# A change to a kernel

A Trainium2 kernel in raw Bass. Each change is traced through the code before it is run; then its result is given, and at the end why.

## The inputs

The reference program's inputs, by name, type and shape:

~~~text
L0_attn_x: float32 [1, 2048, 128]
L0_attn_W_in_o: float32 [128, 512]
L0_attn_b_in_o: float32 [512]
L0_attn_W_out_o: float32 [256, 128]
L0_attn_b_out_o: float32 [128]
L0_attn_W_in_i: float32 [256, 512]
L0_attn_conv_w: float32 [256, 4]
L0_attn_conv_b: float32 [256]
L0_attn_W_xp: float32 [256, 160]
L0_attn_W_dt: float32 [128, 256]
L0_attn_b_dt: float32 [256]
L0_attn_A_log: float32 [256, 16]
L0_attn_D_skip: float32 [256]
L0_attn_W_out_i: float32 [256, 256]
L0_ffn_ln1_w: float32 [128]
L0_ffn_ln1_b: float32 [128]
L0_ffn_q_w: float32 [128, 128]
L0_ffn_q_b: float32 [128]
L0_ffn_k_w: float32 [128, 128]
L0_ffn_k_b: float32 [128]
L0_ffn_v_w: float32 [128, 128]
L0_ffn_v_b: float32 [128]
L0_ffn_o_w: float32 [128, 128]
L0_ffn_o_b: float32 [128]
L0_ffn_ln2_w: float32 [128]
L0_ffn_ln2_b: float32 [128]
L0_ffn_router_w: float32 [128, 16]
L0_ffn_fc1_w: float32 [16, 128, 512]
L0_ffn_fc1_b: float32 [16, 512]
L0_ffn_fc2_w: float32 [16, 512, 128]
L0_ffn_fc2_b: float32 [16, 128]
L1_attn_Wq: float32 [128, 128]
L1_attn_Wk: float32 [128, 128]
L1_attn_Wv: float32 [128, 128]
L1_attn_Wo: float32 [128, 128]
L1_ffn_router_w: float32 [8, 128]
L1_ffn_experts_bias: float32 [8]
L1_ffn_w1: float32 [8, 128, 256]
L1_ffn_w3: float32 [8, 128, 256]
L1_ffn_w2: float32 [8, 256, 128]
L1_ffn_sw1: float32 [1, 128, 256]
L1_ffn_sw3: float32 [1, 128, 256]
L1_ffn_sw2: float32 [1, 256, 128]
~~~

## The kernel

This version passes the check below. Parts that the changes do not touch are left out, as marked.

~~~python
from contextlib import ExitStack
import concourse.bass as bass
from concourse import mybir
ALU = mybir.AluOpType
ACT = mybir.ActivationFunctionType
AX = mybir.AxisListType
F32 = mybir.dt.float32
BF16 = mybir.dt.bfloat16
I32 = mybir.dt.int32
P = 128
T = 2048
D = 128
NT = T // P
CW = 512
NC = T // CW
DI = 256
NM = DI // P
NS = 16
HALF = T // 2
EPS = 1e-5
NEG = -3.0e38
NH = 16
HD = D // NH
SCORE_SCALE = HD ** -0.5
ROWS = 9 * HD
E0, F0, CAP = 16, 512, 2 * (T // 16)
E1, F1 = 8, 256
SLOTS = E0 * CAP
def ds(i, n):
    return bass.ds(i * n, n)
def program(nc, a, out):
    with ExitStack() as ctx:
        ctx.enter_context(nc.allow_non_contiguous_dma(reason="small per-channel vectors"))
        def sb(name, shape, dt=F32):
            return ctx.enter_context(nc.sbuf_tensor(name, shape, dt))
        def sem(name):
            return ctx.enter_context(nc.semaphore(name))
        arena = sb("arena", [P, 18, T])
        extra = sb("extra", [P, 4112])
        psum_a = ctx.enter_context(nc.psum_tensor("psum_a", [P, T], F32))
        psum_b = ctx.enter_context(nc.psum_tensor("psum_b", [P, T], F32))
        psum_ab = [psum_a, psum_b]
        def slot(i):
            return arena[:, i, :]
        def pair(i):
            return arena[:, i:i + 2, :]
        def tiled(ap):
            return ap.rearrange("p (t d) -> p t d", d=D)
        ident = sb("ident", [P, P])
        ident_bf = sb("ident_bf", [P, P], BF16)
# ... lines 51 to 53 left out
        mask_q = sb("mask_q", [P, P], BF16)
# ... lines 55 to 81 left out
        NCONST = 9
# ... lines 83 to 85 left out
        NORMS = ["ln_a", "ln_b", "ln_b1", "ln_b2", "ln_c", "ln_d"]
        tile_stats, tile_aggr, var_ready, std_ready, rstd_ready, tile_normed = (
            sem(n) for n in ("tile_stats", "tile_aggr", "var_ready", "std_ready", "rstd_ready", "tile_normed"))
        def normed(name):
            return NC * (NORMS.index(name) + 1)
        def turn_normed(e, name, xn, filled):
            for c in range(NC):
                e.wait_ge(tile_normed, normed(name) - NC + c + 1)
                for t in range(4 * c, 4 * c + 4):
                    i = e.transpose(psum_a[:, t * P:(t + 1) * P], xn[:, t * P:(t + 1) * P], ident[:, :])
                i.then_inc(filled, 1)
        def read_turned(e, xT, filled, read):
            for c in range(NC):
                e.wait_ge(filled, c + 1)
                e.activation(xT[:, c * CW:(c + 1) * CW], psum_a[:, c * CW:(c + 1) * CW], ACT.Copy).then_inc(read, 1)
        counts = {"dve": 0, "act": 0, "pool": 0}
        def dve_link(e, ins):
            counts["dve"] += 1
            ins.then_inc(dve_step, 1)
            e.wait_ge(dve_step, counts["dve"])
        def act_link(e, ins):
            counts["act"] += 1
            ins.then_inc(act_step, 1)
            e.wait_ge(act_step, counts["act"])
        def pool_link(e, ins):
            counts["pool"] += 1
            ins.then_inc(pool_step, 1)
            e.wait_ge(pool_step, counts["pool"])
# ... lines 114 to 138 left out
        def norm_act(e, name):
            e.wait_ge(var_ready, NORMS.index(name) + 1)
            e.activation(spread[:, :], spread[:, :], ACT.Sqrt).then_inc(std_ready, 1)
# ... lines 142 to 201 left out
        MAMBA_LOADS = 13
        def row_of(v):
            return v.rearrange("(a n) -> a n", a=1).to_broadcast([P, v.shape[0]])
# ... lines 205 to 229 left out
        CONSTS = 12
        def mamba_pool(e):
# ... lines 232 to 235 left out
            e.tensor_tensor(tiled(x_tok), tiled(x_tok), b_out_row.unsqueeze(1).to_broadcast([P, NT, D]), ALU.add).then_inc(x_scaled, 1)
            def state(step, first=False):
                e.wait_ge(c_copied, step + 1)
                e.wait_ge(scan_done, 2 * step + 1)
                if not first:
                    e.wait_ge(y_added, 2 * step - 1)
                e.tensor_tensor(hc[:, 0, :], hs[:, 0, :], c_copy, ALU.mult).then_inc(hc0_done, 1)
# ... lines 243 to 245 left out
        def mamba_pe(e):
            e.wait_ge(consts_ready, CONSTS)
            e.wait_ge(mamba_weights_loaded, 16 * MAMBA_LOADS)
            def piece(n, emit, free=None):
                if n >= 2:
                    e.wait_ge(piece_freed, n - 1)
                emit(psum_ab[n % 2]).then_inc(piece_filled, 1)
            def transposes(ps):
                for t in range(NT):
                    i = e.transpose(ps[:, t * P:(t + 1) * P], xn[:, t * P:(t + 1) * P], ident[:, :])
                return i
            def product(lhs, rhs, m=P):
                def emit(ps):
                    for c in range(NC):
                        for k in range(len(lhs)):
                            i = e.matmul(ps[0:m, c * CW:(c + 1) * CW], lhs[k], rhs[k][:, c * CW:(c + 1) * CW],
                                         start=(k == 0), stop=(k == len(lhs) - 1))
                    return i
                return emit
# ... lines 265 to 280 left out
            for h in range(2):
                if h:
                    e.wait_ge(yg_ready, h)
                cols = slice(h * HALF, (h + 1) * HALF)
                def spread_row(r, dst, done):
                    for c in range(2):
                        i = e.matmul(dst[:, c * CW:(c + 1) * CW], select[:, bass.ds(r, 1), :].rearrange("p a b -> p (a b)"),
                                     bc_parts[:, h * HALF + c * CW:h * HALF + (c + 1) * CW], start=True, stop=True)
                    i.then_inc(done, 1)
                def add_y(m, step, start, stop):
                    e.wait_ge((hc0_done, hc1_done)[m], step + 1)
                    for c in range(2):
                        i = e.matmul(psum_b[:, m * HALF + c * CW:m * HALF + (c + 1) * CW], ident[:, :],
                                     hc[:, m, c * CW:(c + 1) * CW], start=start, stop=stop, skip_group_check=True)
                    i.then_inc(y_added, 1)
# ... lines 296 to 301 left out
                spread_row(NS, psum_a[:, HALF:T], c_spread)
                def state(n, first=False, ahead=True):
                    step = h * NS + n
                    e.wait_ge(hc1_done, step + 1)
                    e.wait_ge(c_copied, step + 1)
                    spread_row(NS + n + 1, psum_a[:, HALF:T], c_spread)
                    if ahead:
                        e.wait_ge(dBu_done, step + 2)
                        spread_row(n + 2, psum_a[:, 0:HALF], b_spread)
                    for m in range(NM):
                        add_y(m, step, first, False)
# ... lines 313 to 318 left out
                for m in range(NM):
                    add_y(m, h * NS + NS - 1, False, True)
            def out_tokens(ps):
                for t in range(NT):
                    for k in range(NM):
                        i = e.matmul(ps[:, t * P:(t + 1) * P], out_i[:, k, t * P:(t + 1) * P], w_out_o[:, k, :],
                                     start=(k == 0), stop=(k == NM - 1))
                return i
# ... lines 327 to 331 left out
        def mamba_act(e):
# ... lines 333 to 335 left out
            def read(n, dst, func, bias=None, m=P):
                e.wait_ge(piece_filled, n + 1)
                if bias is None:
                    e.activation(dst, psum_ab[n % 2][0:m, :], func).then_inc(piece_freed, 1)
                else:
                    e.activation(dst, psum_ab[n % 2][0:m, :], func, bias=bias).then_inc(piece_freed, 1)
# ... lines 342 to 366 left out
            e.wait_ge(a_ready, 1)
            def decay(h, n, b, first=False):
                if not first:
                    e.wait_ge(scan_done, 2 * (h * NS + n) - 2)
                for m in range(NM):
                    e.activation(dA[b][:, m, :], delta[:, m, h * HALF:(h + 1) * HALF], ACT.Exp,
                                 scale=a_neg[:, m, bass.ds(n, 1)]).then_inc(dA_ready, 1)
            def copy_c(step, first=False):
                e.wait_ge(c_spread, step + 1)
                if not first:
                    e.wait_ge(hc0_done, step)
                e.activation(c_copy, psum_a[:, HALF:T], ACT.Copy).then_inc(c_copied, 1)
# ... lines 379 to 388 left out
        def mamba_dve(e):
# ... lines 390 to 423 left out
            for h in range(2):
                cols = slice(h * HALF, (h + 1) * HALF)
                def weighted_input(n, b):
                    e.wait_ge(b_spread, h * NS + n + 1)
                    e.tensor_tensor(dBu[b], du[:, :, cols], psum_a[:, 0:HALF].unsqueeze(1).to_broadcast([P, NM, HALF]),
                                    ALU.mult).then_inc(dBu_done, 1)
                def state(n, b, first=False, last=False):
                    step = h * NS + n
                    e.wait_ge(dBu_done, step + 1)
                    if not first:
                        e.wait_ge(hc0_done, step)
                        e.wait_ge(hc1_done, step)
                    for m in range(NM):
                        e.wait_ge(dA_ready, 2 * step + m + 1)
                        start = 0.0 if h == 0 else carry[:, m, bass.ds(n, 1)]
                        e.tensor_tensor_scan(hs[:, m, :], dA[b][:, m, :], dBu[b][:, m, :], start, ALU.mult, ALU.add).then_inc(scan_done, 1)
                    if not last:
                        weighted_input(n + 1, 1 - b)
                    e.wait_ge(scan_done, 2 * step + 2)
                    if h == 0:
                        e.tensor_copy(carry[:, :, bass.ds(n, 1)], hs[:, :, HALF - 1:HALF])
                    e.wait_ge(c_copied, step + 1)
                    if not first:
                        e.wait_ge(y_added, 2 * step)
                    e.tensor_tensor(hc[:, 1, :], hs[:, 1, :], psum_a[:, HALF:T], ALU.mult).then_inc(hc1_done, 1)
# ... lines 449 to 466 left out
            e.wait_ge(piece_filled, 16)
            e.wait_ge(x_scaled, 1)
            e.tensor_tensor(x1, psum_ab[15 % 2][:, :], x_tok, ALU.add).then_inc(x1_ready, 1)
            e.wait_ge(x1_ready, 1)
        QT = NT
        GROUPS = []
        for c in range(NC):
            for j in range(0, 4 * c, 2):
                GROUPS.append((c, [(j, CW, 0, 0), (j + 1, CW, CW, 0)]))
            if c == 0:
                GROUPS += [(0, [(0, CW, 0, P), (1, CW, CW, 2 * P)]), (0, [(2, CW, 0, 3 * P), (3, CW, CW, 4 * P)])]
            else:
                GROUPS += [(c, [(4 * c, 4 * P, 0, P), (4 * c + 1, 3 * P, CW, P)]),
                           (c, [(4 * c + 2, 2 * P, 0, P), (4 * c + 3, P, 2 * P, P)])]
        NG = len(GROUPS)
        NP = NG // 2
        LAST = [max(g for g in range(NG) if GROUPS[g][0] == c) for c in range(NC)]
        FIRST = [min(g for g in range(NG) if GROUPS[g][0] == c) for c in range(NC)]
        MAX_PIECES = [(i, c) for i in range(QT) for c in range(i // 4 + 1)]
        NB = 3
        AHEAD_MAX = 16
        def step_order(turns, maxima=True, early=True, scores=True):
            order = []
            queue = [("max", n, 1) for n in range(AHEAD_MAX, len(MAX_PIECES))] if maxima else []
            found = len(queue)
            queue += [("max", n, 2) for n in range(AHEAD_MAX)] if early else []
            if maxima:
                queue.insert(min(found + 3, len(queue)), ("maxrow", 0, 1))
            for t in range(NG):
                g = t + 2
                if g < NG or scores:
                    order.append(("scores", g % NG, g // NG))
                share = 2 if t < NG - 2 else 1 if t == NG - 2 else 0
                order += queue[0:share]
                del queue[0:share]
                if t % 2:
                    order.append(("context", t // 2, 0))
                    for c in range(NC - 1):
                        if turns and t // 2 == LAST[c] // 2 + 1:
                            order.append(("turn", c, 0))
            return order + queue + ([("turn", NC - 1, 0)] if turns else [])
        def ring_of(order):
            return [x for x in order if x[0] in ("max", "maxrow", "turn", "skip")]
        ORDERS = [step_order(turns=False), step_order(turns=True)]
        ORDERS[1] += [("skip", 0, 0)] * (-(len(ring_of(ORDERS[0])) + len(ring_of(ORDERS[1]))) % NB)
        RINGS = [ring_of(order) for order in ORDERS]
        PAIR = sum(len(ring) for ring in RINGS)
        PAIRS = NH // 2
        LAST_ORDERS = [step_order(turns=False, early=False), step_order(turns=True, maxima=False, early=False, scores=False)]
        LAST_RINGS = [ring_of(order) for order in LAST_ORDERS]
        FIRST_RING = ([("max", n, 1) for n in range(len(MAX_PIECES))] + [("max", n, 2) for n in range(3)] + [("maxrow", 0, 1)]
                      + [("max", n, 2) for n in range(3, AHEAD_MAX)])
        AHEAD = NB + -len(FIRST_RING) % NB
        START = AHEAD + len(FIRST_RING)
        def is_last(pair):
            return isinstance(pair, int) and pair == PAIRS - 1
        def order_of(pair, b):
            return (LAST_ORDERS if is_last(pair) else ORDERS)[b]
        def rings_of(pair):
            return LAST_RINGS if is_last(pair) else RINGS
        def first_piece(pair, b):
            return START + pair * PAIR + b * len(rings_of(pair)[0])
        def phase(pair, b):
            return (START + b * len(rings_of(pair)[0])) % NB
        def turned(pair, c):
            return first_piece(pair, 1) + rings_of(pair)[1].index(("turn", c, 0)) + 1
        class Attention:
            pass
        def attention(L, x_in, norm, w_cols, wt_raw):
# ... lines 536 to 541 left out
            s.parts_stored = sem(f"att{L}_parts_stored")
            s.ring_filled = sem(f"att{L}_ring_filled")
            s.ring_freed = sem(f"att{L}_ring_freed")
            s.scores_filled = sem(f"att{L}_scores_filled")
            s.exp_done = sem(f"att{L}_exp_done")
# ... lines 547 to 564 left out
            s.q_dram = nc.dram_tensor(f"q_parts{L}", [NH, 3, HD, T], BF16).ap()
            s.k_dram = nc.dram_tensor(f"k_parts{L}", [NH, 5, HD, T], BF16).ap()
            s.m_dram = nc.dram_tensor(f"max_rows{L}", [2, 3 * QT, P], BF16).ap()
# ... lines 568 to 588 left out
        def ring(n):
            return psum_b[:, (n % NB) * CW:(n % NB + 1) * CW]
        context_bank = psum_b[:, NB * CW:(NB + 1) * CW]
        def ones_column(b):
            return b * (HD + 1) + HD
        def att_sync(e, s):
# ... lines 595 to 602 left out
            e.wait_ge(s.ones_set, 1)
            def load(q, k, h, b, done):
                for r in range(3):
                    e.dma_start(q[24 * r:24 * r + 24, b, :],
                                s.q_dram[bass.ds(h, 1), :, :, :].rearrange("a i d t -> (a i d) t")).then_inc(done, 16)
                    e.dma_start(k[24 * r:24 * r + 24, b, :],
                                s.k_dram[bass.ds(h, 1), r:r + 3, :, :].rearrange("a i d t -> (a i d) t")).then_inc(done, 16)
            def maxrow(h, b):
                e.wait_ge(s.maxrow_turned, h + 1)
                e.dma_start(s.m_dram[b, :, :], s.mrow[:, b, :]).then_inc(s.maxrow_stored, 16)
                e.wait_ge(s.maxrow_stored, 16 * (h + 1))
                e.dma_start(s.eq[ROWS:ROWS + 3, b, :], s.m_dram[b, :, :].rearrange("(i t) p -> i (t p)", i=3)).then_inc(s.maxrow_loaded[b], 16)
            def step(h, b, load_max=True):
                e.wait_ge(s.context_done, NP * h + 2)
                load(s.eq, s.ek, h + 1, 1 - b, s.e_loaded[1 - b])
                maxrow(h + 1, 1 - b)
                if load_max:
                    load(s.mq, s.mk, h + 3, 1 - b, s.m_loaded[1 - b])
            load(s.mq, s.mk, 0, 0, s.m_loaded[0])
            load(s.mq, s.mk, 1, 1, s.m_loaded[1])
            load(s.eq, s.ek, 0, 0, s.e_loaded[0])
            maxrow(0, 0)
            load(s.mq, s.mk, 2, 0, s.m_loaded[0])
            with e.Fori(0, NH // 2 - 2) as i:
                step(2 * i, 0)
# ... lines 628 to 630 left out
        def att_pool(e, s):
            e.wait_ge(s.xT_read, NC)
            e.memset(s.ek[64:ROWS + 3, :, :], 1.0).then_inc(s.ones_set, 1)
            e.wait_ge(s.ones_set, 1)
            e.memset(s.vs[:, :, :, :], 0.0).then_inc(s.staging_set, 1)
# ... lines 636 to 639 left out
            def stage(h, b):
                e.tensor_copy(s.vs[:, b, :, ones_column(b) - HD:ones_column(b)], tiled(s.v)[:, :, bass.ds(h * HD, HD)]).then_inc(s.value_staged, 1)
            def later(h, b):
                e.wait_ge(s.context_done, NP * (h - 1) + 2)
                stage(h, b)
# ... lines 645 to 649 left out
        def att_pe(e, s):
            if s.wt_raw is not None:
                e.wait_ge(tile_normed, normed(s.norm) - NC + 1)
                for i in range(4):
# ... lines 654 to 657 left out
            for n in range(2):
                for c in range(NC):
                    if n == 0:
                        e.wait_ge(s.xT_read, c + 1)
                    i = e.matmul(psum_ab[1 - n][:, c * CW:(c + 1) * CW], s.w[:, n, :], s.xT[:, c * CW:(c + 1) * CW], start=True, stop=True)
                i.then_inc(s.qkv_filled, 1)
            e.wait_ge(s.qkv_read, 1)
            for t in range(NT):
                i = e.matmul(psum_b[:, t * P:(t + 1) * P], s.xT[:, t * P:(t + 1) * P], s.w[:, 2, :], start=True, stop=True)
            i.then_inc(s.qkv_filled, 1)
            e.wait_ge(s.qkv_read, 3)
            e.sem_inc(s.ring_filled, AHEAD)
            e.sem_inc(s.context_done, 2)
            def ring_wait(at):
                e.wait_ge(s.ring_freed, at - NB + 1)
            def ring_piece(h, b, n, x):
                ps, kind, k = ring(n), x[0], x[1]
                if kind == "max":
                    i, c = MAX_PIECES[k]
                    width = min(CW, (i + 1) * P - c * CW)
                    diagonal = c == i // 4
                    m = e.matmul(ps[:, 0:width], s.mq[0:ROWS, b, i * P:(i + 1) * P], s.mk[0:ROWS, b, c * CW:c * CW + width],
                                 start=True, stop=not diagonal)
                    if diagonal:
                        m = e.matmul(ps[:, width - P:width], ident_bf[:, :], mask_q[:, :], start=False, stop=True)
                else:
                    e.wait_ge(s.maxrow_split, h + 1)
                    m = e.transpose(ps[:, 0:64].bitcast(BF16), s.mparts[:, :], ident_bf[:, :])
                m.then_inc(s.ring_filled, 1)
            def scores_group(h, b, g):
                c, blocks = GROUPS[g]
                e.wait_ge(s.exp_done, NG * h + g + 1)
                for j, width, at, masked in blocks:
                    ps = psum_a[:, (g % 2) * HALF + at:(g % 2) * HALF + at + width]
                    m = e.matmul(ps, s.ek[0:ROWS + 3, b, j * P:(j + 1) * P], s.eq[0:ROWS + 3, b, (c + 1) * CW - width:(c + 1) * CW],
                                 start=True, stop=not masked)
                    if masked:
                        m = e.matmul(ps[:, 0:masked], ident_bf[:, :], mask_k[:, CW - masked:CW], start=False, stop=True)
                m.then_inc(s.scores_filled, 1)
            def context(h, b, p):
                c = GROUPS[2 * p][0]
                e.wait_ge(s.exp_done, NG * h + 2 * p + 4)
                if 2 * p == FIRST[c]:
                    e.wait_ge(s.context_read, NC * h + c + 1)
                for g in (2 * p, 2 * p + 1):
                    for j, width, at, masked in GROUPS[g][1]:
                        k = j % 4
                        m = e.matmul(context_bank[32 * k:32 * k + 32, CW - width:CW], s.vs[:, b, j, :], s.pt[:, g % 4, at:at + width],
                                     start=(j < 4), stop=(j >= 4 * c), skip_group_check=True)
                m.then_inc(s.context_done, 1)
            def turn(pair, c, n):
                e.wait_ge(s.context_read, NC * (2 * pair + 1) + c + 2)
                for t in range(4):
                    m = e.matmul(ring(n)[:, 32 * t:32 * t + 2 * (HD + 1)], s.oe[:, c, t * P:(t + 1) * P], sum_groups[:, :],
                                 start=True, stop=True)
                m.then_inc(s.ring_filled, 1)
            def step(pair, b):
                h, idx = 2 * pair + b, 0
                for kind, k, ahead in order_of(pair, b):
                    if kind == "scores":
                        if ahead and k == 0:
                            e.wait_ge(s.e_loaded[1 - b], 96 * (pair + b + 1))
                            e.wait_ge(s.maxrow_loaded[1 - b], 16 * (pair + b + 1))
                        scores_group(h + ahead, (b + ahead) % 2, k)
                    elif kind == "context":
                        if k == 0:
                            e.wait_ge(s.value_staged, h + 1)
                        context(h, b, k)
                    else:
                        if kind == "max" and ahead == 2 and k == 0:
                            e.wait_ge(s.m_loaded[b], 96 * (pair + 2))
                        ring_wait(first_piece(pair, b) + idx)
                        if kind == "skip":
                            e.wait_ge(s.ring_filled, first_piece(pair, b) + idx)
                            e.sem_inc(s.ring_filled, 1)
                        elif kind == "turn":
                            turn(pair, k, phase(pair, b) + idx)
                        else:
                            ring_piece(h + ahead, (b + ahead) % 2, phase(pair, b) + idx, (kind, k))
                        idx += 1
            e.wait_ge(s.m_loaded[0], 96)
            for n, (kind, k, ahead) in enumerate(FIRST_RING):
                if (kind, k, ahead) == ("max", 0, 2):
                    e.wait_ge(s.m_loaded[1], 96)
                ring_wait(AHEAD + n)
                ring_piece(ahead - 1, ahead - 1, AHEAD + n, (kind, k))
            e.wait_ge(s.e_loaded[0], 96)
            e.wait_ge(s.maxrow_loaded[0], 16)
            scores_group(0, 0, 0)
            scores_group(0, 0, 1)
            with e.Fori(0, PAIRS - 1) as i:
                step(i, 0)
                step(i, 1)
            step(PAIRS - 1, 0)
            step(PAIRS - 1, 1)
            e.wait_ge(s.ring_freed, turned(PAIRS - 1, NC - 1))
            for t in range(NT):
                i = e.transpose(psum_a[:, t * P:(t + 1) * P], s.ctx[:, t * P:(t + 1) * P], ident[:, :])
# ... lines 756 to 760 left out
        def att_act(e, s):
            if s.wt_raw is not None:
                e.wait_ge(s.weights_turned, 1)
                e.activation(s.w[:, :, :].rearrange("p a n -> p (a n)"), psum_b[:, 0:4 * P], ACT.Copy).then_inc(s.weights_read, 1)
            read_turned(e, s.xT, s.xT_filled, s.xT_read)
            for n, (scale, bias) in enumerate(((SCORE_SCALE, q_b_scaled), (1.0, k_b))):
                e.wait_ge(s.qkv_filled, n + 1)
                if s.L == 0:
                    e.activation(s.full[n], psum_ab[1 - n][:, :], ACT.Identity, scale=scale, bias=bias).then_inc(s.qkv_read, 1)
                else:
                    e.activation(s.full[n], psum_ab[1 - n][:, :], ACT.Copy, scale=scale).then_inc(s.qkv_read, 1)
            if s.L == 1:
                e.wait_ge(s.qkv_filled, 3)
                e.activation(s.v, psum_b[:, :], ACT.Copy).then_inc(s.qkv_read, 1)
            e.wait_ge(s.qkv_read, 3)
            e.sem_inc(s.exp_done, 2)
            e.sem_inc(s.context_read, 1)
            def read_context(pair, c):
                e.wait_ge(s.context_done, NP * (2 * pair) + LAST[c] // 2 + 3)
                e.wait_ge(s.ring_filled, turned(pair - 1, c))
                e.activation(s.oe[:, c, :], context_bank, ACT.Copy).then_inc(s.context_read, 1)
            def exp_group(h, g):
                width = sum(w for _, w, _, _ in GROUPS[g][1])
                e.wait_ge(s.scores_filled, NG * h + g + 1)
                e.wait_ge(s.context_done, NP * h + g // 2 + 1)
                e.activation(s.pt[:, g % 4, 0:width], psum_a[:, (g % 2) * HALF:(g % 2) * HALF + width], ACT.Exp).then_inc(s.exp_done, 1)
            def step(pair, b, last=False):
                for g in range(2, NG + 2):
                    if g < NG or not last:
                        exp_group(2 * pair + b + g // NG, g % NG)
                    if b == 0 and g - 2 in LAST:
                        read_context(pair, LAST.index(g - 2))
            exp_group(0, 0)
            exp_group(0, 1)
# ... lines 795 to 801 left out
        def att_dve(e, s, finish):
# ... lines 803 to 805 left out
                dve_link(e, e.tensor_tensor(s.rest, s.full[n], parts[:, 0, :], ALU.subtract))
                dve_link(e, e.tensor_copy(parts[:, 1, :], s.rest))
                e.tensor_tensor(parts[:, 2, :], s.rest, parts[:, 1, :], ALU.subtract).then_inc(s.qk_split, 1)
                e.wait_ge(s.qk_split, n + 1)
            if s.L == 0:
                e.wait_ge(s.qkv_filled, 3)
                e.tensor_tensor(tiled(s.v), tiled(psum_b[:, :]), v_b_row.unsqueeze(1).to_broadcast([P, NT, D]), ALU.add).then_inc(s.qkv_read, 1)
            e.wait_ge(s.qkv_read, 3)
            dve_link(e, e.memset(s.mpart, NEG))
            dve_link(e, e.memset(s.mparts, 0.0))
            e.sem_inc(s.ring_freed, AHEAD)
            def link(h, k, ins):
                ins.then_inc(s.split_step, 1)
                e.wait_ge(s.split_step, 4 * h + k + 1)
            def ring_read(pair, b, ps, number, x):
                h = 2 * pair + b + x[2]
                e.wait_ge(s.ring_filled, number + 1)
                if x[0] == "max":
                    i, c = MAX_PIECES[x[1]]
                    width = min(CW, (i + 1) * P - c * CW)
                    e.tensor_reduce(s.mpart[:, i, c:c + 1], ps[:, 0:width], AX.X, ALU.max).then_inc(s.ring_freed, 1)
                    if x[1] == len(MAX_PIECES) - 1:
                        e.wait_ge(s.ring_freed, number + 1)
                        link(h, 0, e.tensor_reduce(s.mneg, s.mpart, AX.X, ALU.max, negate=True))
                        link(h, 1, e.tensor_copy(s.mparts[:, 0:16], s.mneg))
                        link(h, 2, e.tensor_tensor(s.mrest, s.mneg, s.mparts[:, 0:16], ALU.subtract))
                        link(h, 3, e.tensor_copy(s.mparts[:, 16:32], s.mrest))
                        e.tensor_tensor(s.mparts[:, 32:48], s.mrest, s.mparts[:, 16:32], ALU.subtract).then_inc(s.maxrow_split, 1)
                elif x[0] == "maxrow":
                    e.tensor_copy(s.mrow[:, (b + 1) % 2, :], ps[0:48, 0:64].bitcast(BF16)).then_inc(s.maxrow_turned, 1)
                    e.wait_ge(s.maxrow_turned, h + 1)
                    e.sem_inc(s.ring_freed, 1)
                elif x[0] == "skip":
                    e.wait_ge(s.ring_freed, number)
                    e.sem_inc(s.ring_freed, 1)
                else:
                    c = x[1]
                    got = ps[:, 0:P].rearrange("p (t k) -> p t k", k=32)[:, :, 0:2 * (HD + 1)].rearrange("p t (g j) -> p t g j", g=2)
                    e.reciprocal(s.recip[:, c % 2, :, :], got[:, :, :, HD]).then_inc(s.recip_ready, 1)
                    e.wait_ge(s.recip_ready, NC * pair + c + 1)
                    e.tensor_tensor(tiled(s.ctx)[:, 4 * c:4 * c + 4, bass.ds(2 * pair * HD, 2 * HD)].rearrange("p t (g j) -> p t g j", g=2),
                                    got[:, :, :, 0:HD], s.recip[:, c % 2, :, :].unsqueeze(3).to_broadcast([P, 4, 2, HD]),
                                    ALU.mult).then_inc(s.ring_freed, 1)
            def add_context(pair, c):
                e.wait_ge(s.context_done, NP * (2 * pair + 1) + LAST[c] // 2 + 3)
                e.tensor_tensor(s.oe[:, c, :], s.oe[:, c, :], context_bank, ALU.add).then_inc(s.context_read, 1)
            def step(pair, b):
                idx = 0
                for x in order_of(pair, b):
                    if x[0] == "context" and b == 1 and 2 * x[1] + 1 in LAST:
                        add_context(pair, LAST.index(2 * x[1] + 1))
                    elif x[0] in ("max", "maxrow", "turn", "skip"):
                        ring_read(pair, b, ring(phase(pair, b) + idx), first_piece(pair, b) + idx, x)
                        idx += 1
            for n, x in enumerate(FIRST_RING):
                ring_read(-1, 1, ring(AHEAD + n), AHEAD + n, x)
            with e.Fori(0, PAIRS - 1) as i:
                step(i, 0)
                step(i, 1)
            step(PAIRS - 1, 0)
            step(PAIRS - 1, 1)
            e.wait_ge(s.out_filled, 1)
            finish(e, s)
        hidden = slot(0)
        hidden2 = slot(2)
        att0 = attention(0, slot(2), "ln_b1", w_att[0], None)
        h_biased = sem("h_biased")
        ln1_scaled = sem("ln1_scaled")
        hidden2_ready = sem("hidden2_ready")
        ATT_LOADS = 16
        def attention_loads(e):
            names = ("q", "k", "v", "o")
            for i, n in enumerate(names):
                e.dma_start(w_att[0][:, i, :], a[f"L0_ffn_{n}_w"]).then_inc(attention_weights_loaded, 16)
                e.dma_start(w_raw[:, i, :], a[f"L1_attn_W{n}"]).then_inc(attention_weights_loaded, 16)
            for dst, src in ((q_b, "q_b"), (k_b, "k_b")):
                e.dma_start(dst, a[f"L0_ffn_{src}"].rearrange("(p a) -> p a", a=1)).then_inc(attention_weights_loaded, 16)
            for dst, src in ((ln1_w, "ln1_w"), (ln1_b, "ln1_b"), (v_b_row, "v_b"), (o_b_row, "o_b"), (ln2_w, "ln2_w"), (ln2_b, "ln2_b")):
                e.dma_start(dst, row_of(a[f"L0_ffn_{src}"])).then_inc(attention_weights_loaded, 16)
        def wide(row):
            return row.unsqueeze(1).to_broadcast([P, NT, D])
        def att0_before_dve(e):
            norm_dve(e, "ln_b", x1, hidden)
            e.wait_ge(attention_weights_loaded, 16 * ATT_LOADS)
            e.tensor_scalar(q_b_scaled, q_b, SCORE_SCALE, None, ALU.mult)
            norm_dve(e, "ln_b1", hidden, att0.xn, affine=(ln1_w, ln1_b))
        def att0_before_pool(e):
            e.wait_ge(attention_weights_loaded, 16 * ATT_LOADS)
            e.wait_ge(tile_normed, normed("ln_b1"))
            e.tensor_tensor(tiled(hidden), tiled(hidden), wide(o_b_row), ALU.add).then_inc(h_biased, 1)
            e.wait_ge(h_biased, 1)
        def att0_finish(e, s):
            e.wait_ge(h_biased, 1)
            e.tensor_tensor(hidden2, psum_b[:, :], hidden, ALU.add).then_inc(hidden2_ready, 1)
            e.wait_ge(hidden2_ready, 1)
        def top_two(e, link, logits, picks, E, expert_ids, largest, second, spare, spare2, index):
            def wide_e(v):
                return v.unsqueeze(2).to_broadcast([P, NT, E])
            source = logits
            for k, value in enumerate((largest, second)):
                link(e, e.tensor_reduce(value, source, AX.X, ALU.max))
                link(e, e.tensor_tensor(spare, source, wide_e(value), ALU.is_equal))
                link(e, e.scalar_tensor_tensor(spare, spare, -64.0, expert_ids, ALU.mult, ALU.add))
                link(e, e.tensor_reduce(index, spare, AX.X, ALU.min))
                link(e, e.tensor_scalar(index, index, 64.0, None, ALU.add))
                link(e, e.tensor_tensor(picks[k], expert_ids, wide_e(index), ALU.is_equal))
# ... lines 912 to 917 left out
        KF = F0 // P
        ST = CAP // P
# ... lines 920 to 928 left out
        small = arena[:, 12:14, :].rearrange("p a n -> p (a n)")
        def cut(at, n):
            return small[:, at:at + n]
        def by_expert(v, E=E0):
            return v.rearrange("p (t e) -> p t e", e=E)
# ... lines 934 to 937 left out
        before = cut(2560, 512).rearrange("p (t s e) -> p t s e", s=2, e=E0)
        largest, second, index, total, = (cut(3072 + 16 * i, 16) for i in range(4))
# ... lines 940 to 944 left out
        DUMP = SLOTS
        xin_dram = nc.dram_tensor("expert_inputs", [SLOTS + 2 * T, D], F32).ap()
        eout_dram = nc.dram_tensor("expert_outputs", [SLOTS + P, D], F32).ap()
# ... lines 948 to 962 left out
        def moe0_zero(e):
            e.wait_ge(zeros_set, 1)
            rows_each = 1024 // D
            for i in range(SLOTS // (P * rows_each)):
                e.dma_start(xin_dram[i * P * rows_each:(i + 1) * P * rows_each, :].rearrange("(p r) d -> p (r d)", p=P),
                            zeros[:, :]).then_inc(dram_zeroed, 16)
            e.dma_start(eout_dram[SLOTS:SLOTS + P, :], zeros[:, 0:D]).then_inc(dram_zeroed, 16)
        ZEROED = 16 * (SLOTS // (P * 8) + 1)
# ... lines 971 to 975 left out
            def weights(x, b):
                e.dma_start(fc1[:, b, :], a["L0_ffn_fc1_w"][bass.ds(x, 1), :, :].rearrange("a d f -> (a d) f")).then_inc(fc_loaded[b], 16)
                e.dma_start(fc2[:, b, :, :], a["L0_ffn_fc2_w"][bass.ds(x, 1), :, :].rearrange("a (k p) n -> p (a k) n", p=P)).then_inc(fc_loaded[b], 16)
            def inputs(x, b):
                e.dma_start(x_exp[:, b, :, :], xin_dram[bass.ds(x * CAP, CAP), :].rearrange("(s p) d -> p s d", p=P)).then_inc(x_exp_loaded[b], 16)
            def store(x, b):
                e.wait_ge(y_exp_ready, x + 1)
                e.dma_start(eout_dram[bass.ds(x * CAP, CAP), :].rearrange("(s p) d -> p s d", p=P), y_exp[:, b, :, :]).then_inc(y_exp_stored[b], 16)
# ... lines 984 to 988 left out
            def follow(x, b, more=True):
                if more:
                    e.wait_ge(x_exp_read, x + 1)
                    inputs(x + 2, b)
                store(x, b)
                if more:
                    weights(x + 2, b)
# ... lines 996 to 1018 left out
        def moe0_pe(e):
# ... lines 1020 to 1030 left out
            e.wait_ge(routed, 1)
            def up(x, pair, b, first=False):
                ps = psum_ab[b]
                e.wait_ge(x_exp_loaded[b], 16 * (pair + 1))
                for s in range(ST):
                    i = e.transpose(ps[:, s * P:(s + 1) * P], x_exp[:, b, s, :], ident[:, :])
                i.then_inc(x_exp_turned, 1)
                e.wait_ge(fc_loaded[b], 32 * (pair + 1))
                e.wait_ge(x_exp_read, x + 1)
                for k in range(KF):
                    i = e.matmul(ps[:, CW + k * CAP:CW + (k + 1) * CAP], fc1[:, b, k * P:(k + 1) * P], x_expT[:, b, :], start=True, stop=True)
                i.then_inc(h_filled, 1)
            def down(x, b):
                ps = psum_ab[b]
                e.wait_ge(h_ready, x + 1)
                for s in range(ST):
                    o = ps[:, 3 * CW + s * P:3 * CW + (s + 1) * P]
                    e.matmul(o, ones_row[:, :], fc2_b[:, ds(x, D)], start=True, stop=False)
                    for k in range(KF):
                        i = e.matmul(o, h_exp[:, b, k, s * P:(s + 1) * P], fc2[:, b, k, :], start=False, stop=(k == KF - 1))
                i.then_inc(y_filled, 1)
# ... lines 1052 to 1064 left out
            def hidden_units(x, b):
                e.wait_ge(h_filled, x + 1)
                for k in range(KF):
                    i = e.activation(h_exp[:, b, k, :], psum_ab[b][:, CW + k * CAP:CW + (k + 1) * CAP], ACT.Gelu,
                                     bias=fc1_b[:, bass.ds(x * KF + k, 1)])
                i.then_inc(h_ready, 1)
# ... lines 1071 to 1073 left out
        def moe0_dve(e):
# ... lines 1075 to 1082 left out
            def wide_e(v):
                return v.unsqueeze(2).to_broadcast([P, NT, E0])
# ... lines 1085 to 1120 left out
            def expert(x, pair, b):
                ps = psum_ab[b]
                e.wait_ge(x_exp_turned, x + 1)
                e.tensor_copy(x_expT[:, b, :], ps[:, 0:CAP]).then_inc(x_exp_read, 1)
            def outputs(x, pair, b, first=False):
                e.wait_ge(y_filled, x + 1)
                if not first:
                    e.wait_ge(y_exp_stored[b], 16 * pair)
                e.tensor_scalar(y_exp[:, b, :, :], psum_ab[b][:, 3 * CW:3 * CW + CAP].rearrange("p (s d) -> p s d", d=D),
                                1.0 - 0.2, None, ALU.mult).then_inc(y_exp_ready, 1)
            def both(i, first=False):
                expert(2 * i, i, 0)
                expert(2 * i + 1, i, 1)
                outputs(2 * i, i, 0, first)
                outputs(2 * i + 1, i, 1, first)
# ... lines 1136 to 1149 left out
        def att1_before_dve(e):
            norm_dve(e, "ln_c", x2, att1.xn)
        def att1_finish(e, s):
            e.tensor_tensor(x3, psum_b[:, :], x2, ALU.add).then_inc(x3_ready, 1)
            e.wait_ge(x3_ready, 1)
        xf, xfT = slot(2), slot(3)
        KH = F1 // P
# ... lines 1157 to 1169 left out
        UNITS = (E1 + 1) * NC
# ... lines 1171 to 1181 left out
            def weights(names, x, b):
                gate, up, down = (a[f"L1_ffn_{n}"][bass.ds(x, 1), :, :] for n in names)
                e.dma_start(w_gate[:, b, :], gate.rearrange("a d f -> (a d) f")).then_inc(expert_loaded[b], 16)
                e.dma_start(w_up[:, b, :], up.rearrange("a d f -> (a d) f")).then_inc(expert_loaded[b], 16)
                e.dma_start(w_down[:, b, :, :], down.rearrange("a (k p) n -> p (a k) n", p=P)).then_inc(expert_loaded[b], 16)
# ... lines 1187 to 1195 left out
        def moe1_pool(e):
            e.wait_ge(x3_ready, 1)
            e.iota(ids1_int, pattern=[[0, NT], [1, E1]], base=0, channel_multiplier=0).then_inc(moe1_iota, 1)
        def moe1_pe(e):
# ... lines 1200 to 1208 left out
            def gate_up(c, b, u, first):
                ps = psum_ab[c % 2]
                for m, w, k in ((1, w_up, 0), (1, w_up, 1), (0, w_gate, 1), (0, w_gate, 0)):
                    if (m, k) == (0, 0) and not first:
                        e.wait_ge(unit_added, u - 1)
                    i = e.matmul(ps[:, (KH * m + k) * CW:(KH * m + k + 1) * CW], w[:, b, k * P:(k + 1) * P],
                                 xfT[:, c * CW:(c + 1) * CW], start=True, stop=True)
                i.then_inc(units_filled, 1)
            def down(c, b, u):
                e.wait_ge(prod_ready, u + 1)
                for t in range(4):
                    for k in range(KH):
                        i = e.matmul(psum_ab[c % 2][:, t * P:(t + 1) * P], prod[:, c % 2, k, t * P:(t + 1) * P], w_down[:, b, k, :],
                                     start=(k == 0), stop=(k == KH - 1))
                i.then_inc(down_filled, 1)
            def next_unit(c, b, u, first=False):
                if c == 0:
                    e.wait_ge(expert_loaded[b], 48 * (next_unit.pair + 1))
                gate_up(c, b, u, first)
# ... lines 1228 to 1239 left out
            def expert_units(x, b, pair, nxt):
                for c in range(1, NC):
                    next_unit(c, b, NC * x + c)
                    down(c - 1, b, NC * x + c - 1)
                next_unit.pair = nxt
                next_unit(0, 1 - b, NC * (x + 1))
                down(NC - 1, b, NC * x + NC - 1)
# ... lines 1247 to 1254 left out
        def moe1_act(e):
# ... lines 1256 to 1260 left out
            e.activation(share1, share1, ACT.Exp).then_inc(gap_exp, 1)
            def unit(c, u, first=False):
                e.wait_ge(units_filled, u + 1)
                if not first:
                    e.wait_ge(prod_ready, u - 1)
                e.activation(silu_g[:, c % 2, :], psum_ab[c % 2][:, 0:KH * CW], ACT.Silu).then_inc(silu_ready, 1)
# ... lines 1267 to 1271 left out
        def moe1_dve(e):
# ... lines 1273 to 1284 left out
            def wide_e(v):
                return v.unsqueeze(2).to_broadcast([P, NT, E1])
# ... lines 1287 to 1290 left out
            e.wait_ge(weights1_ready, 1)
            def product(c, u, first=False):
                e.wait_ge(silu_ready, u + 1)
                if not first:
                    e.wait_ge(down_filled, u - 1)
                e.tensor_tensor(prod[:, c % 2, :, :].rearrange("p k n -> p (k n)"), silu_g[:, c % 2, :],
                                psum_ab[c % 2][:, KH * CW:2 * KH * CW], ALU.mult).then_inc(prod_ready, 1)
            def add(c, x, u):
                e.wait_ge(down_filled, u + 1)
                for k in range(4):
                    t = 4 * c + k
                    i = e.scalar_tensor_tensor(x3[:, t * D:(t + 1) * D], psum_ab[c % 2][:, k * P:(k + 1) * P],
                                               weight1[:, t, bass.ds(x, 1)], x3[:, t * D:(t + 1) * D], ALU.mult, ALU.add)
                i.then_inc(unit_added, 1)
# ... lines 1305 to 1333 left out
        def _(e):
            e.memset(zeros[:, :], 0.0).then_inc(zeros_set, 1)
            constants_pool(e)
            mamba_pool(e)
            att0_before_pool(e)
            att_pool(e, att0)
            moe0_pool(e)
            att_pool(e, att1)
            moe1_pool(e)
        @block.scalar
        def _(e):
            mamba_act(e)
            norm_act(e, 'ln_b')
            norm_act(e, 'ln_b1')
            att_act(e, att0)
            moe0_act(e)
            norm_act(e, 'ln_c')
            att_act(e, att1)
            moe1_act(e)
        @block.vector
        def _(e):
            mamba_dve(e)
            att0_before_dve(e)
            att_dve(e, att0, att0_finish)
            moe0_dve(e)
            att1_before_dve(e)
            att_dve(e, att1, att1_finish)
            moe1_dve(e)
        @block.tensor
        def _(e):
            mamba_pe(e)
            att_pe(e, att0)
            moe0_pe(e)
            att_pe(e, att1)
            moe1_pe(e)
_INS = [
# ... lines 1370 to 1377 left out
_OUTS = [((1, 2048, 128), 'float32')]
def kernel(**inputs):
# ... lines 1380 to 1385 left out
    for name in _INS:
        v = _np.ascontiguousarray(inputs[name])
        arrays[f"in_{name}_dram"] = v
        args[name] = nc.dram_tensor(f"in_{name}_dram", v.shape, _mybir.dt.from_np(v.dtype), kind="ExternalInput").ap()
    shape, dtype = _OUTS[0]
    out = nc.dram_tensor("out_0_dram", shape, _mybir.dt.from_np(_np.dtype(dtype)), kind="ExternalOutput").ap()
# ... lines 1392 to 1395 left out
~~~

## The check

Each version is built for the chip and then run in the instruction-level simulator with its race detector on. The run must end, and the outputs must be finite and agree with the reference within bounds. A version can fail by a data race, a semaphore race, a deadlock, NaN or inf, wrong values, a read of memory that it has not written, or a refusal by the build. The simulator fills memory that was never written with NaN and refuses most reads of bytes that still belong to an earlier tile.

## Change 1, to the kernel above

~~~diff
--- before.py
+++ after.py
@@ -482,35 +482,44 @@
         NP = NG // 2
         LAST = [max(g for g in range(NG) if GROUPS[g][0] == c) for c in range(NC)]
         FIRST = [min(g for g in range(NG) if GROUPS[g][0] == c) for c in range(NC)]
-        MAX_PIECES = [(i, c) for i in range(QT) for c in range(i // 4 + 1)]
+        MAX_PIECES = [[(0, 0, P, 0), (1, 0, 2 * P, P)]]
+        MAX_PIECES += [[(i, c, min(CW, (i + 1) * P - c * CW), 0)] for i in range(2, QT) for c in range(i // 4 + 1)]
         NB = 3
-        AHEAD_MAX = 16
+        AHEAD_MAX = 18
         def step_order(turns, maxima=True, early=True, scores=True):
+            def vector_time(x):
+                if x[0] == "max":
+                    return sum(60 + b[2] for b in MAX_PIECES[x[1]]) + (900 if x[1] == len(MAX_PIECES) - 1 else 0)
+                return 200
             order = []
             queue = [("max", n, 1) for n in range(AHEAD_MAX, len(MAX_PIECES))] if maxima else []
             found = len(queue)
             queue += [("max", n, 2) for n in range(AHEAD_MAX)] if early else []
             if maxima:
                 queue.insert(min(found + 3, len(queue)), ("maxrow", 0, 1))
+            total = sum(vector_time(x) for x in queue) + (NC * 600 if turns else 0)
+            done = 0
             for t in range(NG):
                 g = t + 2
                 if g < NG or scores:
                     order.append(("scores", g % NG, g // NG))
-                share = 2 if t < NG - 2 else 1 if t == NG - 2 else 0
-                order += queue[0:share]
-                del queue[0:share]
+                while len(queue) > (2 if early else 0) and done < total * (t + 1) / (NG if early else 3 * NG // 5):
+                    done += vector_time(queue[0])
+                    order.append(queue.pop(0))
                 if t % 2:
                     order.append(("context", t // 2, 0))
+                    if turns and t in LAST:
+                        done += 600
                     for c in range(NC - 1):
                         if turns and t // 2 == LAST[c] // 2 + 1:
                             order.append(("turn", c, 0))
             return order + queue + ([("turn", NC - 1, 0)] if turns else [])
         def ring_of(order):
-            return [x for x in order if x[0] in ("max", "maxrow", "turn", "skip")]
+            return [x for x in order if x[0] in ("max", "maxrow", "turn")]
         ORDERS = [step_order(turns=False), step_order(turns=True)]
-        ORDERS[1] += [("skip", 0, 0)] * (-(len(ring_of(ORDERS[0])) + len(ring_of(ORDERS[1]))) % NB)
         RINGS = [ring_of(order) for order in ORDERS]
         PAIR = sum(len(ring) for ring in RINGS)
+        assert PAIR % NB == 0
         PAIRS = NH // 2
         LAST_ORDERS = [step_order(turns=False, early=False), step_order(turns=True, maxima=False, early=False, scores=False)]
         LAST_RINGS = [ring_of(order) for order in LAST_ORDERS]
@@ -673,13 +682,12 @@
             def ring_piece(h, b, n, x):
                 ps, kind, k = ring(n), x[0], x[1]
                 if kind == "max":
-                    i, c = MAX_PIECES[k]
-                    width = min(CW, (i + 1) * P - c * CW)
-                    diagonal = c == i // 4
-                    m = e.matmul(ps[:, 0:width], s.mq[0:ROWS, b, i * P:(i + 1) * P], s.mk[0:ROWS, b, c * CW:c * CW + width],
-                                 start=True, stop=not diagonal)
-                    if diagonal:
-                        m = e.matmul(ps[:, width - P:width], ident_bf[:, :], mask_q[:, :], start=False, stop=True)
+                    for i, c, width, at in MAX_PIECES[k]:
+                        diagonal = c == i // 4
+                        m = e.matmul(ps[:, at:at + width], s.mq[0:ROWS, b, i * P:(i + 1) * P], s.mk[0:ROWS, b, c * CW:c * CW + width],
+                                     start=True, stop=not diagonal)
+                        if diagonal:
+                            m = e.matmul(ps[:, at + width - P:at + width], ident_bf[:, :], mask_q[:, :], start=False, stop=True)
                 else:
                     e.wait_ge(s.maxrow_split, h + 1)
                     m = e.transpose(ps[:, 0:64].bitcast(BF16), s.mparts[:, :], ident_bf[:, :])
@@ -727,10 +735,7 @@
                         if kind == "max" and ahead == 2 and k == 0:
                             e.wait_ge(s.m_loaded[b], 96 * (pair + 2))
                         ring_wait(first_piece(pair, b) + idx)
-                        if kind == "skip":
-                            e.wait_ge(s.ring_filled, first_piece(pair, b) + idx)
-                            e.sem_inc(s.ring_filled, 1)
-                        elif kind == "turn":
+                        if kind == "turn":
                             turn(pair, k, phase(pair, b) + idx)
                         else:
                             ring_piece(h + ahead, (b + ahead) % 2, phase(pair, b) + idx, (kind, k))
@@ -821,9 +826,9 @@
                 h = 2 * pair + b + x[2]
                 e.wait_ge(s.ring_filled, number + 1)
                 if x[0] == "max":
-                    i, c = MAX_PIECES[x[1]]
-                    width = min(CW, (i + 1) * P - c * CW)
-                    e.tensor_reduce(s.mpart[:, i, c:c + 1], ps[:, 0:width], AX.X, ALU.max).then_inc(s.ring_freed, 1)
+                    for i, c, width, at in MAX_PIECES[x[1]]:
+                        m = e.tensor_reduce(s.mpart[:, i, c:c + 1], ps[:, at:at + width], AX.X, ALU.max)
+                    m.then_inc(s.ring_freed, 1)
                     if x[1] == len(MAX_PIECES) - 1:
                         e.wait_ge(s.ring_freed, number + 1)
                         link(h, 0, e.tensor_reduce(s.mneg, s.mpart, AX.X, ALU.max, negate=True))
@@ -834,9 +839,6 @@
                 elif x[0] == "maxrow":
                     e.tensor_copy(s.mrow[:, (b + 1) % 2, :], ps[0:48, 0:64].bitcast(BF16)).then_inc(s.maxrow_turned, 1)
                     e.wait_ge(s.maxrow_turned, h + 1)
-                    e.sem_inc(s.ring_freed, 1)
-                elif x[0] == "skip":
-                    e.wait_ge(s.ring_freed, number)
                     e.sem_inc(s.ring_freed, 1)
                 else:
                     c = x[1]
@@ -854,7 +856,7 @@
                 for x in order_of(pair, b):
                     if x[0] == "context" and b == 1 and 2 * x[1] + 1 in LAST:
                         add_context(pair, LAST.index(2 * x[1] + 1))
-                    elif x[0] in ("max", "maxrow", "turn", "skip"):
+                    elif x[0] in ("max", "maxrow", "turn"):
                         ring_read(pair, b, ring(phase(pair, b) + idx), first_piece(pair, b) + idx, x)
                         idx += 1
             for n, x in enumerate(FIRST_RING):
~~~

### Trace

1. The diff in order.
 - `MAX_PIECES` becomes a list of lists of (i, c, width, at). Rows 0 and 1 share one piece.
 - `AHEAD_MAX` goes from 16 to 18.
 - `step_order` paces the queue by an estimated Vector time instead of a fixed share.
 - The `skip` entries go and `assert PAIR % NB == 0` arrives.
 - `ring_piece` (TensorE) loops over the blocks of a piece in one `psum_b` ring bank.
 - The `skip` branches go in PE and DVE. They touched `ring_filled` and `ring_freed`.
 - `ring_read` (VectorE) reduces each block into `s.mpart` and increments `ring_freed` once.

2. Group constants. With NC = 4 the groups per c number 2, 4, 6, 8, so NG = 20 and NP = 10. LAST = [1, 5, 11, 19] and FIRST = [0, 2, 6, 12]. The old maximum pieces were 4·(1+2+3+4) = 40; the new ones are 1 + 38 = 39. Index 38 is (15, 3, 512, 0), so `x[1] == len(MAX_PIECES) - 1` still names the last block row.

3. Ring lengths. Does the assert hold? Order 0 has 21 late maxima, 18 early ones and one maxrow, which is 40. Order 1 adds 4 turns, giving 44. PAIR = 84 = 3·28, so the assert passes and no skip is needed.

4. Start offsets. FIRST_RING has 39 + 3 + 1 + 15 = 58 entries. `AHEAD = NB + -len(FIRST_RING) % NB` is 3 + 2 = 5, where it was 3 before. START = 63, and 63 % 3 = 0. `phase(pair, 0)` = 0; `phase(pair, 1)` = 103 % 3 = 1. `first_piece(0, 1)` = 103, bank 1. The last pair starts at 63 + 588 = 651, bank 0, and its b = 1 part at 651 + 22 = 673, with 673 % 3 = 1 and phase (63 + 22) % 3 = 1. Piece numbers and banks agree throughout.

5. Does AHEAD = 5 break the initial counts? PE adds 5 to `ring_filled`, DVE adds 5 to `ring_freed`. The first piece has number 5, bank 2. `ring_wait(5)` wants `ring_freed` ≥ 3, numbers 6 and 7 want 4 and 5, and number 8 (bank 2 again) wants 6, which is the first real release. DVE waits for `ring_filled` ≥ 6 for its first read. Three banks, three pieces in flight: exact.

6. ACT waits on `turned(pair - 1, c)`. For pair 0, `first_piece(-1, 1)` = 63 − 84 + 40 = 19, and turn 3 is at index 43, so the wait is for 63. After FIRST_RING `ring_filled` is 5 + 58 = 63, which is reached. The other c have smaller values. For pair 7 the preceding pair is 6, with the ordinary rings. PE's final wait is `turned(7, 3)` = 673 + 3 + 1 = 677, which DVE's last release meets.

7. Can maxrow come too late? PE at t = 18 issues `("scores", 0, 1)` after waiting on `maxrow_loaded[1 - b]`. If maxrow followed it in the order, PE would wait on itself. Times: piece 0 costs 188 + 316 = 504; the 18 early pieces sum to 8692; the late 21 sum to 11116 + 900 = 12016; maxrow 200. The total is 20908, or 23308 with turns. The queue inserts maxrow at index 24, after pieces 0, 1, 2 of the head after: done = 12016 + 504 + 444 + 572 = 13536.
 - Order 0: 13536 < 1045.4·(t + 1) first at t + 1 = 13, so t = 12.
 - Order 1: 1800 more has been added at t = 1, 5, 11, so 15336 < 1165.4·(t + 1) first at t + 1 = 14, so t = 13.
 - Last order 0: divisor 3·20//5 = 12; maxrow is at done = 12016 < 12216 at t = 11.
 All three precede t = 18.

8. Is everything in the queue emitted? With `early` the loop holds back at least two entries; `return order + queue` appends the remainder. Those are early pieces 16 and 17. The next step starts at index 18 with ahead 1. For head 1, FIRST_RING gives 0 to 17. Last order 1 has an empty queue, so the `while` is never entered and only its 4 turns remain.

9. Could the new interleaving form a cycle? DVE follows the same `order_of`, so its k-th ring read matches PE's k-th fill. `add_context` waits only for a context PE issues at the same position, and every ring item before it was issued earlier by PE. PE's `ring_wait` at number n needs release n − 3, which comes earlier in the shared order. `context` at FIRST[c] waits for `context_read`, supplied by DVE or ACT at LAST of the previous c. The maxrow transpose waits on `maxrow_split`, made by DVE after ring index 20, before index 24. All edges go to earlier positions.

10. Head buffers `mq`, `mk`. Sync reloads buffer 1 − b for head h + 3 only in or after `maxrow(h + 1, 1 - b)`, which waits on `maxrow_turned`. In the order all 39 pieces of head h + 1 precede that maxrow. The early pieces of head h + 2 wait on `m_loaded[b]` at k == 0, which is still the first of them. Moving from 16 to 18 does not change who fills the bytes.

11. The merged piece in PSUM. Row 0: main matmul `ps[:, 0:128]` with start, mask matmul same columns with stop. Row 1: main `ps[:, 128:384]` with start, mask at `ps[:, 256:384]` without start. Suspicion: does row 1's start spoil row 0? The Trainium skill's PSUM page says `first_mm` clears only written bits of the bank and quadrants, not data. Row 0 has already received its mask, so no later accumulate touches columns 0 to 127. Row 1's mask finds its bits set and adds. Extent 384 fits the 512-column bank; the third ring bank ends below `context_bank`. An open-group refusal does not arise either: row 0's group is stopped over its whole width before row 1 starts.

12. Completion for the piece. `m` ends as row 1's mask matmul, and the TensorE page states matmuls complete in program order, so `ring_filled` covers all four writes.

13. The two reduces on VectorE: only the second increments `ring_freed`. Can PE refill while the first still reads? The PSUM page gives VectorE's queue as strict FIFO, and the VectorE page says the next op does not start until the pipe empties; the held-start exception does not make a second reduce of 256 columns finish before a first of 128. The increment therefore also follows the first's read. The two write different words of `s.mpart`, rows 0 and 1. The later reduction over `s.mpart` waits on `ring_freed` at number + 1, dozens of pieces on.

14. WAR on `s.mpart`: piece 0 of the next head follows `link(h, 0, ...)`, which waits for the reduction reading `s.mpart`. `mparts` is rewritten only after a later last piece, behind the transpose in PE order.

15. Removed waits. The skip branches carried `wait_ge(s.ring_filled, ...)` and `wait_ge(s.ring_freed, number)`, both protecting their own `sem_inc`. Those increments are gone too. The remaining `sem_inc(s.ring_freed, 1)` in maxrow follows a wait on `maxrow_turned`.

16. Parts of `attention`, `att_act` and `att_sync` are left out; nothing printed there depends on the old piece count. The riskiest new access is the first unsignalled reduce of the merged piece, closed by `m.then_inc(s.ring_freed, 1)` on an in-order engine; next is the maxrow position, closed by t = 12, 13 and 11 before 18. The forecast is that the run ends with correct values.

Verdict before the run: it passes the check (chance of passing: 90 in 100).

### Result

The version passed the check.

## Why change 1 passed

A near version deadlocked:

~~~text
DeadlockException: Deadlock detected!
simulate(): machine quiescent with 15 timeline(s) still parked — deadlock:
  Core 0: DVE waits for PE, PE waits for SP, SP waits for DVE.
  The program has branches, so an instruction said to be still to come may never run.
  Core 0: DVE is stuck at I-3555 (TensorReduce, kernel.py:830): att0_ring_filled (Sem145) is 671 and must be >= 672. 
~~~

From that version to this one:

~~~diff
--- before.py
+++ after.py
@@ -504,5 +504,5 @@
                 if g < NG or scores:
                     order.append(("scores", g % NG, g // NG))
-                while len(queue) > 2 and done < total * (t + 1) / NG:
+                while len(queue) > (2 if early else 0) and done < total * (t + 1) / (NG if early else 3 * NG // 5):
                     done += vector_time(queue[0])
                     order.append(queue.pop(0))
~~~

In `LAST_ORDERS[0]` there are no early pieces, so the queue is 21 late maxima and, last, `("maxrow", 0, 1)`. PE must issue both the last piece and that maxrow before `("scores", 0, 1)` at t = 18, where it waits on `s.maxrow_loaded[1 - b]`; SP fills that only after `s.maxrow_turned` from DVE. This rule comes from the code.

The printed line `len(queue) > (2 if early else 0)` drains the queue to empty, and the divisor `3 * NG // 5` = 12 empties it early: maxrow leaves at done = 12016 < 12216, t = 11.

The near version kept `len(queue) > 2`, so piece 38 and maxrow stayed in the queue and were appended by `return order + queue`, after t = 19. The message fits exactly: the last pair starts at 63 + 7·84 = 651, piece 38 has ring index 20, so number 671; DVE's TensorReduce needs `ring_filled` 672 and it is 671. PE, not having reached piece 38, waits for SP; SP waits for DVE. PE's wait is likely `s.maxrow_loaded[1]`; the message names only the engines.

In the ordinary orders the two entries held back are early pieces 16 and 17, which nothing issued before them in that step waits for.

The trace in hindsight. The decisive step is 7: it asks whether maxrow can come after the scores that need it, and its figure for the last order, t = 11, recounts correctly (12016 against 12216), as do 20908, 23308, t = 12 and t = 13. Step 8 names the two held-back entries rightly, for the orders with early pieces.

Step 9 is false in one place: "after ring index 20, before index 24" holds for `ORDERS[0]` alone. In `ORDERS[1]` turns 0 and 1 come first, giving 22 and 26; in the last order it is 20 and 21. Its conclusion stands.

Step 16 ranks the unsignalled reduce above the maxrow position, which the near run shows to be the sharper edge. The pass settles the doubt about a cycle; it settles nothing about the chip's timing of the two reduces.

To carry over. When a change paces a shared work queue and holds entries back, check each special last order for which entries are left over, and whether an instruction before the leftovers waits, through other engines, on one of them.
